# Sigmoid cross-attention followed by a top-one routed mixture-of-experts feed-forward layer

A Trainium2 kernel in raw Bass, and a series of changes to it. Each change is traced through the code, then its result is given.

The kernel normalises 1024 tokens, attends to 77 context keys per batch and adds the residual. A router then picks one of eight experts per token and gives the token a row in one of `NT` = 15 tiles of 128 slots. GpSimd scatters the token rows to `slots_dram`, SP loads them back as `srow` in three parts, and the first `DIRECT` tiles reach `sxnT` sooner through one-hot matmuls into `direct_ps`. For each tile TensorE runs `up` and `down`, ScalarE the GELU, and VectorE `add_b2` and `finish`, with `normalise` and `copy_T` for the tiles from `DIRECT` on; GpSimd scatters the results to `out`. The order between engines comes from hand-written semaphores; in the tile loops their counts stand for tiles taken in a fixed order.

## The inputs

The reference program's inputs, by name, type and shape:

~~~text
x: float32 [2, 512, 128]
ctx_1024: float32 [2, 77, 128]
L0_xattn_Wq: float32 [128, 128]
L0_xattn_bq: float32 [128]
L0_xattn_Wk: float32 [128, 128]
L0_xattn_bk: float32 [128]
L0_xattn_Wv: float32 [128, 128]
L0_xattn_bv: float32 [128]
L0_xattn_Wo: float32 [128, 128]
L0_xattn_bo: float32 [128]
L0_ffn_switch_w: float32 [128, 8]
L0_ffn_switch_b: float32 [8]
L0_ffn_w1: float32 [8, 128, 512]
L0_ffn_b1: float32 [8, 512]
L0_ffn_w2: float32 [8, 512, 128]
L0_ffn_b2: float32 [8, 128]
~~~

## The kernel

This version passes the check below. Parts that the changes do not touch are left out, as marked.

~~~python
from contextlib import ExitStack
import numpy as np
import concourse.bass as bass
from concourse import mybir
P = 128
B, S, D = 2, 512, 128
SK = 77
H, DH = 16, 8
E, F = 8, 512
NTOK = B * S
C = NTOK // P
CB = S // P
G = 4
GD = D // G
HG = H // G
KT = 3
KR = -(-HG * SK // KT)
KC = KT * KR
FC = F // P
NX = C - 1
NT = E + NX
W1, W2 = 0, F
WB = 2 * F
WCOLS = 2 * F + FC
MEAN, RSTD, PROB, TOK = D, D + 1, D + 2, D + 3
ROW = D + 4
EPS = 1e-5
DIRECT = 3
AHEAD = 2
LEAD = 4
KW, KB, QB, IDENT = 0, D, D + G, D + G + 1
KMASK = IDENT + P
KSIGN = KMASK + HG
CTX = KSIGN + 1
NFIRST = CTX + B * SK
QW, VW, OW, RW = 0, D, 2 * D, 3 * D
NSECOND = 3 * D + E
VMASK = 0
DESC = VMASK + KT * P
TRI = DESC + E
JUMP = TRI + E * E
BASE = JUMP + E
TILE_NO = BASE + E
NCONST = TILE_NO + NX
TILES_PER = (1 - 2.0 ** -12) / P
ROUND = 1.5 * 2.0 ** 23
def first_constants():
    p = np.arange(P)
    t = np.zeros((P, P + HG + 1), np.float32)
    t[:, 0:P] = np.eye(P)
    for h in range(HG):
        t[:, P + h] = (p % GD) // DH == h
    t[:, P + HG] = -((p // GD) % 2)
    return t
def constants():
    t = np.zeros((P, NCONST), np.float32)
    p = np.arange(P)
    for k in range(KT):
        for r in range(KR):
            key = k * KR + r
            if key < HG * SK:
                t[r, VMASK + k * P:VMASK + (k + 1) * P] = (p % GD) // DH == key // SK
    e = np.arange(E)
    t[:, DESC:DESC + E] = E - e
    t[:, TRI:TRI + E * E] = P * (e[None, :] < e[:, None]).reshape(-1)
    t[:, JUMP:JUMP + E] = (E - 1) * P - P * e
    t[:, BASE:BASE + E] = P * e
    t[:, TILE_NO:TILE_NO + NX] = P * np.arange(NX)
    return t
def build_program(nc, x, w_first, w_second, rows_1, const, weights, b2, out):
    F32, F32R, BF16, I32 = mybir.dt.float32, mybir.dt.float32r, mybir.dt.bfloat16, mybir.dt.int32
    ALU, ACT, AX = mybir.AluOpType, mybir.ActivationFunctionType, mybir.AxisListType.X
    ctx = ExitStack()
    with ctx:
        def sb(name, shape, dt=F32):
            return ctx.enter_context(nc.sbuf_tensor(name, shape, dt))
        def sem(name):
            return ctx.enter_context(nc.semaphore(name))
# ... lines 79 to 129 left out
        slot = sb("slot", [P, C], I32)
        slot_no = sb("slot_no", [P, DIRECT * P])
        slot_no_i = sb("slot_no_i", [P, DIRECT * P], I32)
        shift2 = sb("shift2", [P, C])
        upto = sb("upto", [1, B, E])
# ... lines 135 to 141 left out
        srow, sxn, sxnT, y_sb, o_sb = (
            shared[:, NT * at:NT * (at + n)].rearrange("p (i n) -> p i n", i=NT)
            for at, n in ((0, ROW), (ROW, D), (ROW + D, P), (ROW + D + P, D), (ROW + 2 * D + P, D)))
        hT = shared[:, NT * (ROW + 3 * D + P):NT * (ROW + 3 * D + P) + 3 * F].rearrange("p (i n) -> p i n", i=3)
        x1n, x1_part = xn, q_part[:, 0]
        one_hot = q_stack[:].rearrange("p b g s -> p (b g) s")
        w_sb = sb("w_sb", [P, NT, WCOLS])
        b2_sb = sb("b2_sb", [P, NT, D])
        pair = [ctx.enter_context(nc.psum_tensor(f"pair{i}", [P, 2, 512], F32)) for i in range(2)]
        bank = [ctx.enter_context(nc.psum_tensor(f"bank{i}", [P, 512], F32)) for i in range(4)]
# ... lines 152 to 164 left out
        mean_ps = pair[1][:, 1, KT * P:KT * P + E]
        h_ps = [pair[1][:, 0, :], pair[1][:, 1, :]]
        direct_ps = bank[0][:, 0:DIRECT * P]
        t_ps = [bank[0], bank[1]]
        f_ps = [bank[2], bank[3]]
        slots_dram = nc.dram_tensor("slots_dram", (NT * P, ROW), F32).ap()
        x_in = [sem(f"x_in{b}") for b in range(B)]
        first_in, second_in, cst_in, brow_in = sem("first_in"), sem("second_in"), sem("cst_in"), sem("brow_in")
        w_in, b2_in = sem("w_in"), sem("b2_in")
        wx_in = [sem(f"wx_in{i}") for i in range(NX)]
        slot_no_ok, shift2_ok, x1n_ok, x1_high_ok = sem("slot_no_ok"), sem("shift2_ok"), sem("x1n_ok"), sem("x1_high_ok")
        x1_low_ok, one_hot_ok, direct_ok, direct_copied = (sem("x1_low_ok"), sem("one_hot_ok"), sem("direct_ok"),
                                                           sem("direct_copied"))
        blank_ok, blanked, stored = sem("blank_ok"), sem("blanked"), sem("stored")
        sent = [sem("sent"), sem("sent_last")]
        srow_in = [sem(f"srow_in{i}") for i in range(3)]
        pool_step, dve_step = sem("pool_step"), sem("dve_step")
        half_ok, heat_ok, ones_ok, sel_zero, tok_ok = (sem("half_ok"), sem("heat_ok"), sem("ones_ok"), sem("sel_zero"),
                                                       sem("tok_ok"))
        wkrep_ok, ctxrep_ok, bvm_ok, tri_ok, sel_ok = (sem("wkrep_ok"), sem("ctxrep_ok"), sem("bvm_ok"),
                                                       sem("tri_ok"), sem("sel_ok"))
        rw_ok = sem("rw_ok")
        aggr_ok, rstd_ok, xn_ok, xT_ok, xT_copied = (sem("aggr_ok"), sem("rstd_ok"), sem("xn_ok"),
                                                     sem("xT_ok"), sem("xT_copied"))
        xb_ok = sem("xb_ok")
        k_ok, kpart_ok, kblk_ok, v_ok, v_read, vblk_ok = (sem("k_ok"), sem("kpart_ok"), sem("kblk_ok"),
                                                          sem("v_ok"), sem("v_read"), sem("vblk_ok"))
        q_ok, qhi_ok, qlo_ok, stack_ok = sem("q_ok"), sem("qhi_ok"), sem("qlo_ok"), sem("stack_ok")
        stacked = [sem(f"stacked{i}") for i in range(2)]
        score_ok, prob_ok, att_ok, att_copied = sem("score_ok"), sem("prob_ok"), sem("att_ok"), sem("att_copied")
        y_ok, x1_ok, aggr2_ok, rstd2_ok = sem("y_ok"), sem("x1_ok"), sem("aggr2_ok"), sem("rstd2_ok")
        x1T_ok, x1T_copied, logit_ok, logit_read = sem("x1T_ok"), sem("x1T_copied"), sem("logit_ok"), sem("logit_read")
        lsub_ok, sig_ok, chosen_ok, rank_ok, rank_read = (sem("lsub_ok"), sem("sig_ok"), sem("chosen_ok"),
                                                          sem("rank_ok"), sem("rank_read"))
        slot_ok, owner_ok, prob_row_ok = sem("slot_ok"), sem("owner_ok"), sem("prob_row_ok")
        sxn_ok, sT_ok, sT_copied, h_ok, gelu_ok, f_ok, f_read, o_ok = (
            sem("sxn_ok"), sem("sT_ok"), sem("sT_copied"), sem("h_ok"), sem("gelu_ok"), sem("f_ok"),
            sem("f_read"), sem("o_ok"))
        units = [(0, t, pr) for pr in range(2) for t in range(KT)] + [(1, t, pr) for t in range(KT) for pr in range(2)]
        ATT_AFTER = {(b, t): 1 + max(n for n, u in enumerate(units) if u[:2] == (b, t)) for b in range(B) for t in range(KT)}
        ACT_STACKS = (0, 2)
        srow_parts = [(DIRECT, DIRECT + LEAD), (0, DIRECT), (DIRECT + LEAD, NT)]
        block = ctx.enter_context(nc.Block())
        @block.sync
        def _(sp):
            xv = x.rearrange("(c p) d -> p c d", p=P)
            sp.dma_start(x_sb[:, 0:CB, :], xv[:, 0:CB, :]).then_inc(x_in[0], 16)
            sp.dma_start(w2nd[:], w_second).then_inc(second_in, 16)
            sp.dma_start(x_sb[:, CB:C, :], xv[:, CB:C, :]).then_inc(x_in[1], 16)
            sp.dma_start(cst[:], const).then_inc(cst_in, 16)
            sp.dma_start(brow[:], rows_1.to_broadcast([P, 2 * D + E])).then_inc(brow_in, 16)
            sp.wait_ge(blank_ok, 2)
            sp.dma_start(slots_dram.rearrange("(n p) r -> p n r", p=P), blank[:].unsqueeze(1).to_broadcast([P, NT, ROW])
                         ).then_inc(blanked, 16)
            for e in range(0, E, 2):
                sp.dma_start(w_sb[:, e:e + 2, :], weights[e:e + 2].rearrange("e p n -> p e n")).then_inc(w_in, 16)
            sp.dma_start(b2_sb[:, 0:E, :], b2.rearrange("e d -> (e d)").unsqueeze(0).to_broadcast([P, E * D])
                         .rearrange("p (e d) -> p e d", e=E)).then_inc(b2_in, 16)
            sp.wait_ge(sent[0], 16 * (CB + 1))
            sp.wait_ge(sent[1], 16 * (CB - 1))
            for i, (a, z) in enumerate(srow_parts):
                sp.dma_start(srow[:, a:z, :], slots_dram[a * P:z * P, :].rearrange("(n p) r -> p n r", p=P)
                             ).then_inc(srow_in[i], 16)
            sp.wait_ge(owner_ok, 1)
            for i in range(NX):
                e = sp.value_load(owner[0:1, i:i + 1], min_val=0, max_val=E - 1)
                sp.dma_start(w_sb[:, E + i, :], weights[bass.ds(e, 1)].rearrange("e p n -> p (e n)")).then_inc(wx_in[i], 16)
                sp.dma_start(b2_sb[:, E + i, :], b2[bass.ds(e, 1)].to_broadcast([P, D])).then_inc(wx_in[i], 16)
        @block.gpsimd
        def _(pool):
            gp = nc.gpsimd
            gp.memset(heat[:], -0.5).then_inc(heat_ok, 1)
            gp.memset(half[:], -0.5).then_inc(half_ok, 1)
            gp.memset(ctxrep[:, :, HG * SK:KC], 0.0).then_inc(ctxrep_ok, 1)
            gp.memset(sel[:].bitcast(F32), 0.0).then_inc(sel_zero, 1)
            gp.memset(blank[:], 0.0).then_inc(blank_ok, 1)
            pool.wait_ge(blank_ok, 1)
            gp.memset(blank[:, TOK:TOK + 1].bitcast(I32), NTOK).then_inc(blank_ok, 1)
            gp.iota(rows[:, :, TOK:TOK + 1].bitcast(I32).rearrange("p c o -> p (c o)"), pattern=[[P, C]], base=0,
                    channel_multiplier=1).then_inc(tok_ok, 1)
            gp.memset(mean_w[:], 1.0 / D).then_inc(ones_ok, 1)
            gp.memset(kblk[:, :, :, HG * SK:KC].bitcast(F32), 0.0).then_inc(kblk_ok, 1)
            gp.memset(tri_bf[:], 1.0).then_inc(tri_ok, 1)
            for b in range(B):
                cs = slice(b * CB, (b + 1) * CB)
                pool.wait_ge(aggr_ok, b + 1)
                gp.tensor_scalar(var_eps[:, cs], ln1[:, cs, 1], EPS, None, ALU.add).then_inc(pool_step, 1)
                pool.wait_ge(pool_step, b + 1)
                if b == 0:
                    pool.wait_ge(half_ok, 1)
                gp.tensor_tensor(rstd1[:, cs], var_eps[:, cs], half[:, cs], ALU.pow).then_inc(rstd_ok, 1)
            pool.wait_ge(tri_ok, 1)
            gp.affine_select(out=tri_bf[:, 0:P], in_=tri_bf[:, 0:P], compare_op=ALU.is_gt, fill=0.0, base=0,
                             pattern=[[1, P]], channel_multiplier=-1).then_inc(tri_ok, 1)
            pool.wait_ge(brow_in, 16)
            pool.wait_ge(cst_in, 16)
            gp.tensor_tensor(bvm[:], cst[0:KR, VMASK:VMASK + KT * P].rearrange("p (t n) -> p t n", t=KT),
                             brow[0:KR, 0:D].unsqueeze(1).to_broadcast([KR, KT, P]), ALU.mult).then_inc(bvm_ok, 1)
            for b in range(B):
                cs = slice(b * CB, (b + 1) * CB)
                pool.wait_ge(xn_ok, (b + 1) * CB)
                gp.tensor_tensor(x_sb[:, cs, :], x_sb[:, cs, :], brow[:, D:2 * D].unsqueeze(1).to_broadcast([P, CB, D]),
                                 ALU.add).then_inc(xb_ok, 1)
            gp.iota(slot_no_i[:], pattern=[[1, DIRECT * P]], base=0, channel_multiplier=0).then_inc(slot_no_ok, 1)
            pool.wait_ge(slot_no_ok, 1)
            gp.tensor_copy(slot_no[:], slot_no_i[:]).then_inc(slot_no_ok, 1)
            for n in range(C // 2):
                cs = slice(2 * n, 2 * n + 2)
                pool.wait_ge(aggr2_ok, n + 1)
                gp.tensor_scalar(var_eps[:, cs], rows[:, cs, RSTD], EPS, None, ALU.add).then_inc(pool_step, 1)
                pool.wait_ge(pool_step, B + n + 1)
                gp.tensor_tensor(rows[:, cs, RSTD], var_eps[:, cs], half[:, cs], ALU.pow).then_inc(rstd2_ok, 1)
            pool.wait_ge(blanked, 16)
            pool.wait_ge(tok_ok, 1)
            for b in range(B):
                pool.wait_ge(rstd2_ok, (b + 1) * CB // 2)
                pool.wait_ge(prob_row_ok, b + 1)
                pool.wait_ge(slot_ok, b + 1)
                for c in range(b * CB, (b + 1) * CB):
                    gp.indirect_dma_start(slots_dram, bass.IndirectOffsetOnAxis(ap=slot[:, c:c + 1], axis=0),
                                          rows[:, c, :], None, bounds_check=NT * P - 1, oob_is_err=False
                                          ).then_inc(sent[c > CB], 16)
            for i in range(NT):
                pool.wait_ge(o_ok, i + 1)
                gp.indirect_dma_start(out, bass.IndirectOffsetOnAxis(ap=srow[:, i, TOK:TOK + 1].bitcast(I32), axis=0),
                                      o_sb[:, i, :], None, bounds_check=NTOK - 1, oob_is_err=False).then_inc(stored, 16)
            pool.wait_ge(stored, 16 * NT)
        @block.vector
        def _(dve):
            v = nc.vector
            steps = [0]
            def note(ins):
                steps[0] += 1
                ins.then_inc(dve_step, 1)
                return steps[0]
            def need(step):
                dve.wait_ge(dve_step, step)
            def done(ins):
                need(note(ins))
            def normalise_first(b):
                dve.wait_ge(rstd_ok, b + 1)
                for c in range(b * CB, (b + 1) * CB):
                    v.tensor_scalar(xn[:, c, :], x_sb[:, c, :], ln1[:, c, 0:1], rstd1[:, c:c + 1],
                                    ALU.subtract, ALU.mult).then_inc(xn_ok, 1)
            def moments(b):
                dve.wait_ge(x_in[b], 16)
                for c in range(b * CB, (b + 1) * CB):
                    ins = v.bn_stats(stats[:, c, :], x_sb[:, c, :])
                done(ins)
                for c in range(b * CB, (b + 1) * CB):
                    ins = v.bn_aggr(ln1[:, c, :], stats[:, c, :])
                ins.then_inc(aggr_ok, 1)
            def split_low(b):
                dve.wait_ge(qhi_ok, b + 1)
                v.scalar_tensor_tensor(q_part[:, b, 1, :], q_ps[:], w1st[:, QB:QB + 1], q_part[:, b, 0, :].bitcast(F32),
                                       ALU.add, ALU.subtract).then_inc(qlo_ok, 1)
            def copy_stack(n):
                dve.wait_ge(stack_ok, n + 1)
                v.tensor_copy(q_stack[:, n // G, n % G, :], stack_ps[n % 2][:]).then_inc(stacked[n % 2], 1)
# ... lines 324 to 342 left out
            def mask_keys(b):
                dve.wait_ge(kpart_ok, 1)
                for h in range(HG):
                    v.tensor_scalar(kblk[:, b, :, h * SK:(h + 1) * SK], kb[:, b], w1st[:, KMASK + h:KMASK + h + 1], None,
                                    ALU.mult).then_inc(kblk_ok, 1)
# ... lines 348 to 357 left out
            def add_value_bias(b):
                dve.wait_ge(v_read, B)
                dve.wait_ge(bvm_ok, 1)
                v.tensor_tensor(vblk[:, b].rearrange("p t n -> p (t n)"), vtmp[:, b, :],
                                bvm[:].rearrange("p t n -> p (t n)"), ALU.add).then_inc(vblk_ok, 1)
# ... lines 363 to 372 left out
            def add_residual(n):
                dve.wait_ge(y_ok, CB)
                dve.wait_ge(xb_ok, 1)
                v.tensor_tensor(rows[:, n, 0:D], y_ps[0][n], x_sb[:, n, :], ALU.add).then_inc(x1_ok, 1)
            def x1_stats(n):
                dve.wait_ge(x1_ok, n + 1)
                return v.bn_stats(stats[:, n, :], rows[:, n, 0:D])
            def x1_moments(n):
                for m in (n, n + 1):
                    ins = v.bn_aggr(rows[:, m, MEAN:RSTD + 1], stats[:, m, :])
                ins.then_inc(aggr2_ok, 1)
            bc = [P, CB, E]
            rows_of = [slice(b * CB, (b + 1) * CB) for b in range(B)]
            def choose(b):
                cs = rows_of[b]
                dve.wait_ge(logit_ok, CB * (b + 1))
                dve.wait_ge(rstd2_ok, (b + 1) * CB // 2)
                v.tensor_tensor(logit[:, cs, :], logit_ps[b][:, 0:CB * E].rearrange("p (c e) -> p c e", c=CB),
                                rows[:, cs, RSTD:RSTD + 1].to_broadcast(bc), ALU.mult).then_inc(logit_read, 1)
                dve.wait_ge(logit_read, b + 1)
                done(v.tensor_tensor(logit[:, cs, :], logit[:, cs, :],
                                     brow[:, 2 * D:2 * D + E].unsqueeze(1).to_broadcast(bc), ALU.add))
                done(v.tensor_reduce(lmax[:, cs], logit[:, cs, :], AX, ALU.max))
                big = lmax[:, cs].unsqueeze(2).to_broadcast(bc)
                store_shift(b)
                is_big = note(v.tensor_tensor(eq[:, cs, :], logit[:, cs, :], big, ALU.is_equal))
                v.tensor_tensor(lsub[:, cs, :], logit[:, cs, :], big, ALU.subtract).then_inc(lsub_ok, 1)
                need(is_big)
                done(v.tensor_tensor(eq[:, cs, :], eq[:, cs, :], cst[:, DESC:DESC + E].unsqueeze(1).to_broadcast(bc), ALU.mult))
                done(v.tensor_reduce(first[:, cs], eq[:, cs, :], AX, ALU.max))
                v.tensor_tensor(chosen[:, cs, :], eq[:, cs, :], first[:, cs].unsqueeze(2).to_broadcast(bc),
                                ALU.is_equal).then_inc(chosen_ok, 1)
            def prob_reciprocal(b):
                dve.wait_ge(sig_ok, 2 * (b + 1))
                return note(v.reciprocal(lexp[:, rows_of[b], :], sig[:, 1, rows_of[b], :]))
            def prob_exp(b):
                cs = rows_of[b]
                return note(v.tensor_tensor(lexp[:, cs, :], lexp[:, cs, :], sig[:, 0, cs, :], ALU.mult))
            def prob_sum(b):
                return note(v.tensor_reduce(lsum[:, rows_of[b]], lexp[:, rows_of[b], :], AX, ALU.add))
            def prob_store(b):
                v.reciprocal(rows[:, rows_of[b], PROB], lsum[:, rows_of[b]]).then_inc(prob_row_ok, 1)
            def tiles_before(b):
                return note(v.scalar_tensor_tensor(
                    before[:], rounded[:, b, :].unsqueeze(1).to_broadcast([P, E, E]), ROUND,
                    cst[:, TRI:TRI + E * E].rearrange("p (e f) -> p e f", e=E), ALU.subtract, ALU.mult))
            def sum_before(b):
                return note(v.tensor_reduce(opened[:, b, :], before[:], AX, ALU.add))
            def in_slots(b):
                return note(v.tensor_scalar(extra[:, b, :], rounded[:, b, :], ROUND, float(P), ALU.subtract, ALU.mult))
            def store_slots(b, s8):
                with nc.allow_low_precision(reason="slot numbers are whole and small"):
                    v.tensor_reduce(slot[:, rows_of[b]], s8, AX, ALU.add).then_inc(slot_ok, 1)
                return note(v.tensor_reduce(slotf[:, rows_of[b]], s8, AX, ALU.add))
            def store_shift(b):
                cs = rows_of[b]
                v.scalar_tensor_tensor(shift2[:, cs], rows[:, cs, MEAN], -1.0, rows[:, cs, RSTD], ALU.mult, ALU.mult
                                       ).then_inc(shift2_ok, 1)
            def low_part():
                dve.wait_ge(x1_high_ok, 1)
                v.tensor_tensor(x1_part[:, 1, :], x1n[:, rows_of[1], :].rearrange("p c d -> p (c d)"),
                                x1_part[:, 0, :].bitcast(F32), ALU.subtract).then_inc(x1_low_ok, 1)
            def mark_slots(n):
                if n == 0:
                    dve.wait_ge(slot_no_ok, 2)
                v.tensor_scalar(one_hot[:, n, 0:DIRECT * P], slot_no[:], slotf[:, n:n + 1], None, ALU.is_equal).then_inc(one_hot_ok, 1)
            base4 = cst[:, BASE:BASE + E].unsqueeze(1).to_broadcast(bc)
            dve.wait_ge(att_ok, 1)
# ... lines 441 to 459 left out
            exp_ok = prob_exp(0)
            dve.wait_ge(rank_ok, 1)
            step = note(v.tensor_scalar(rounded[:, 0, :], count_ps[0], TILES_PER, ROUND, ALU.mult, ALU.add))
            need(exp_ok)
            sum_ok = prob_sum(0)
            need(step)
            step = tiles_before(0)
            based = note(v.tensor_tensor(s8, rank_ps[0], base4, ALU.add))
            need(sum_ok)
            prob_store(0)
            need(step)
            step = sum_before(0)
            v.scalar_tensor_tensor(late[:], rank_ps[0], P - 0.5, chosen[:, rows_of[0], :], ALU.is_gt, ALU.mult
                                   ).then_inc(rank_read, 1)
            need(step)
            step = note(v.tensor_tensor(jump[:, 0, :], opened[:, 0, :], cst[:, JUMP:JUMP + E], ALU.add))
            s_ok = note(v.tensor_tensor(s8, s8, chosen[:, rows_of[0], :], ALU.mult))
            dve.wait_ge(rank_read, 1)
            need(step)
            step = note(v.tensor_tensor(late[:], late[:], jump[:, 0, :].unsqueeze(1).to_broadcast(bc), ALU.mult))
            extra_ok = in_slots(0)
            need(step)
            step = note(v.tensor_tensor(s8, s8, late[:], ALU.add))
            need(extra_ok)
            need(step)
            slots0_ok = store_slots(0, s8)
            x1_stats(CB)
            pair_ok = note(x1_stats(CB + 1))
            x1_stats(CB + 2)
            need(pair_ok)
            x1_moments(CB)
            done(x1_stats(CB + 3))
            x1_moments(CB + 2)
            v.tensor_scalar(thresh1[:], extra[:, 0, :], P - 0.5, None, ALU.add)
            note(v.tensor_tensor(total[:], opened[:, 0, E - 1:E], extra[:, 0, E - 1:E], ALU.add))
            note(v.tensor_tensor(adjust[:], opened[:, 0, :], extra[:, 0, :], ALU.add))
            step = note(v.tensor_scalar(round1[:], extra[:, 0, :], -1.0 / P, ROUND, ALU.mult, ALU.add))
            need(step)
            v.tensor_copy(upto[:, 0, :], adjust[0:1, :])
            step = note(v.tensor_scalar(opened[:, 0, :], adjust[:], total[:], -1.0, ALU.subtract, ALU.mult))
            need(slots0_ok)
            for n in range(CB - 1):
                mark_slots(n)
            choose(1)
            cs = rows_of[1]
            s8 = slot8[:, cs, :]
            need(prob_reciprocal(1))
            exp_ok = prob_exp(1)
            dve.wait_ge(rank_ok, 2)
            step = note(v.scalar_tensor_tensor(rounded[:, 1, :], count_ps[1], TILES_PER, round1[:], ALU.mult, ALU.add))
            is_late = note(v.tensor_tensor(late[:], rank_ps[1], thresh1[:].unsqueeze(1).to_broadcast(bc), ALU.is_gt))
            need(step)
            step = tiles_before(1)
            s_ok = note(v.scalar_tensor_tensor(s8, rank_ps[1], P - 0.5, jump[:, 0, :].unsqueeze(1).to_broadcast(bc),
                                               ALU.is_gt, ALU.mult))
            need(step)
            step = sum_before(1)
            need(s_ok)
            s_ok = note(v.tensor_tensor(s8, s8, rank_ps[1], ALU.add))
            need(step)
            step = note(v.tensor_tensor(jump[:, 1, :], opened[:, 1, :], opened[:, 0, :], ALU.add))
            is_late = note(v.tensor_tensor(late[:], late[:], chosen[:, cs, :], ALU.mult))
            need(s_ok)
            s_ok = note(v.tensor_tensor(s8, s8, base4, ALU.add))
            need(is_late)
            step = note(v.tensor_tensor(late[:], late[:], jump[:, 1, :].unsqueeze(1).to_broadcast(bc), ALU.mult))
            need(s_ok)
            s_ok = note(v.tensor_tensor(s8, s8, chosen[:, cs, :], ALU.mult))
            sum_ok = prob_sum(1)
            need(s_ok)
            step = note(v.tensor_tensor(s8, s8, late[:], ALU.add))
            need(sum_ok)
            prob_store(1)
            need(step)
            slots1_ok = store_slots(1, s8)
            mark_slots(CB - 1)
            low_part()
            need(slots1_ok)
            for n in range(CB, C):
                mark_slots(n)
            need(in_slots(1))
            done(v.tensor_tensor(upto[:, 1, :], opened[0:1, 1, :], extra[0:1, 1, :], ALU.add))
            done(v.tensor_scalar(upto[:, 1, :], upto[:, 1, :], total[0:1, :], None, ALU.add))
            done(v.tensor_tensor(cmp_t[:], upto[:].unsqueeze(2).to_broadcast([1, B, NX, E]),
                                 cst[0:1, TILE_NO:TILE_NO + NX].unsqueeze(1).unsqueeze(3).to_broadcast([1, B, NX, E]), ALU.is_le))
            done(v.tensor_reduce(owner_f[:], cmp_t[:], AX, ALU.add))
            done(v.scalar_tensor_tensor(owner_s[:], owner_f[:, 0, :], E - 0.5, owner_f[:, 0, :], ALU.is_lt, ALU.mult))
            done(v.tensor_tensor(owner_s[:], owner_s[:], owner_f[:, 1, :], ALU.add))
            v.tensor_scalar(owner[:], owner_s[:], float(E - 1), None, ALU.min).then_inc(owner_ok, 1)
            def srow_arrived(i):
                for n, (a, z) in enumerate(srow_parts):
                    if i == a:
                        dve.wait_ge(srow_in[n], 16)
            def normalise(i):
                srow_arrived(i)
                v.tensor_scalar(sxn[:, i, :], srow[:, i, 0:D], srow[:, i, MEAN:MEAN + 1], srow[:, i, RSTD:RSTD + 1],
                                ALU.subtract, ALU.mult).then_inc(sxn_ok, 1)
            def copy_T(i):
                dve.wait_ge(sT_ok, i - DIRECT + 1)
                v.tensor_copy(sxnT[:, i, :], t_ps[i % 2][:, 0:P]).then_inc(sT_copied, 1)
            def add_b2(i):
                dve.wait_ge(f_ok, i + 1)
                if i == 0:
                    dve.wait_ge(b2_in, 16)
                if i >= E:
                    dve.wait_ge(wx_in[i - E], 32)
                v.tensor_tensor(y_sb[:, i, :], f_ps[i % 2][:, 0:D], b2_sb[:, i, :], ALU.add).then_inc(f_read, 1)
            def finish(i):
                if i < DIRECT:
                    srow_arrived(i)
                dve.wait_ge(f_read, i + 1)
                v.scalar_tensor_tensor(o_sb[:, i, :], y_sb[:, i, :], srow[:, i, PROB:PROB + 1], srow[:, i, 0:D],
                                       ALU.mult, ALU.add).then_inc(o_ok, 1)
            add_b2(0)
            for i in range(DIRECT, DIRECT + LEAD):
                normalise(i)
            for i in range(1, DIRECT - 1):
                add_b2(i)
            for i in range(AHEAD):
                copy_T(DIRECT + i)
            for i in range(DIRECT - 1):
                finish(i)
            for i in range(DIRECT - 1, NT):
                if i >= DIRECT and i + AHEAD < NT:
                    copy_T(i + AHEAD)
                if i + 1 + LEAD < NT:
                    normalise(i + 1 + LEAD)
                add_b2(i)
                finish(i)
        @block.scalar
        def _(act):
            a = nc.scalar
            act.dma_start(w1st[:], w_first).then_inc(first_in, 16)
            act.wait_ge(half_ok, 1)
            a.activation(warm[:, 0:1], half[:, 0:1], ACT.Sigmoid)
            act.wait_ge(first_in, 16)
            a.copy(wkrep[:], w1st[:, KW:KW + D].rearrange("p (g d) -> p g d", g=G).unsqueeze(2).to_broadcast([P, G, 4, GD])
                   ).then_inc(wkrep_ok, 1)
            for b in range(B):
                a.copy(ctxrep[:, b, 0:HG * SK].rearrange("p (h k) -> p h k", h=HG),
                       w1st[:, CTX + b * SK:CTX + (b + 1) * SK].unsqueeze(1).to_broadcast([P, HG, SK])).then_inc(ctxrep_ok, 1)
            def split_high(b):
                act.wait_ge(q_ok, b + 1)
                a.activation(q_part[:, b, 0, :], q_ps[:], ACT.Identity, bias=w1st[:, QB:QB + 1]).then_inc(qhi_ok, 1)
            def copy_stack(n):
                act.wait_ge(stack_ok, n + 1)
                a.copy(q_stack[:, n // G, n % G, :], stack_ps[n % 2][:]).then_inc(stacked[n % 2], 1)
            def sigmoid(n):
                b, t, pr = units[n]
                act.wait_ge(score_ok, n + 1)
                a.activation(probs[:, b, t, 2 * pr:2 * pr + 2, :], pair[n % 2][0:KR, :, :], ACT.Sigmoid,
                             scale=float(DH) ** -0.5).then_inc(prob_ok, 1)
            def copy_x1T(b):
                for c in range(CB):
                    act.wait_ge(x1T_ok, b * CB + c + 1)
                    a.copy(xnT[:, b, c * P:(c + 1) * P], x1T_ps[b][c]).then_inc(x1T_copied, 1)
            def router_sigmoids(b):
                cs = slice(b * CB, (b + 1) * CB)
                act.wait_ge(lsub_ok, b + 1)
                for k, sign in enumerate((1.0, -1.0)):
                    a.activation(sig[:, k, cs, :], lsub[:, cs, :], ACT.Sigmoid, scale=sign).then_inc(sig_ok, 1)
            act.wait_ge(xT_ok, 1)
            a.copy(xnT[:, 0, :], xT_ps[0][:]).then_inc(xT_copied, 1)
            split_high(0)
            copy_stack(ACT_STACKS[0])
            for n in range(len(units)):
                sigmoid(n)
                if n == 0:
                    copy_stack(ACT_STACKS[1])
                if n == 2:
                    split_high(1)
            def normalise_x1(b):
                act.wait_ge(shift2_ok, b + 1)
                for n in range(b * CB, (b + 1) * CB):
                    a.activation(x1n[:, n, :], rows[:, n, 0:D], ACT.Identity, scale=rows[:, n, RSTD:RSTD + 1],
                                 bias=shift2[:, n:n + 1]).then_inc(x1n_ok, 1)
            router_sigmoids(0)
            act.wait_ge(att_ok, B)
            for c in range(CB):
                a.copy(attT[:, 1, c * P:(c + 1) * P], att_ps[1][:, c * P:(c + 1) * P]).then_inc(att_copied, 1)
            for n in range(CB, C):
                act.wait_ge(y_ok, n + 1)
                a.copy(rows[:, n, 0:D], y_ps[1][n - CB]).then_inc(x1_ok, 1)
            copy_x1T(1)
            normalise_x1(0)
            router_sigmoids(1)
            normalise_x1(1)
            act.wait_ge(x1n_ok, C)
            a.activation(x1_part[:, 0, :], x1n[:, CB:C, :].rearrange("p c d -> p (c d)"), ACT.Copy).then_inc(x1_high_ok, 1)
            a.activation(warm[:, 1:2], half[:, 0:1], ACT.Gelu_apprx_tanh)
            act.wait_ge(direct_ok, 1)
            for i in range(DIRECT):
                a.copy(sxnT[:, i, :], direct_ps[:, i * P:(i + 1) * P]).then_inc(direct_copied, 1)
            for i in range(NT):
                act.wait_ge(h_ok, i + 1)
                if i >= 3:
                    act.wait_ge(f_ok, i - 2)
                if i >= E:
                    act.wait_ge(wx_in[i - E], 32)
                for k in range(FC):
                    a.activation(hT[:, i % 3, k * P:(k + 1) * P], h_ps[i % 2][:, k * P:(k + 1) * P], ACT.Gelu_apprx_tanh,
                                 bias=w_sb[:, i, WB + k:WB + k + 1]).then_inc(gelu_ok, 1)
        @block.tensor
        def _(pe):
            mm, tr = nc.tensor.matmul, nc.tensor.transpose
            ident = w1st[:, IDENT:IDENT + P]
            ones_bf = tri_bf[:, P:2 * P]
            def all_stacked(last):
                for par in range(2):
                    if (n := (last + 2 - par) // 2) > 0:
                        pe.wait_ge(stacked[par], n)
            def transpose_x(b):
                for c in range(CB):
                    pe.wait_ge(xn_ok, b * CB + c + 1)
                    ins = tr(xT_ps[b][:, c * P:(c + 1) * P], xn[:, b * CB + c, :], ident)
                ins.then_inc(xT_ok, 1)
            def project_q(b):
                pe.wait_ge(xT_copied, b + 1)
                pe.wait_ge(second_in, 16)
                if b:
                    pe.wait_ge(qlo_ok, b)
                mm(q_ps[:], w2nd[:, QW:QW + D], xnT[:, b, :], start=True, stop=True).then_inc(q_ok, 1)
# ... lines 682 to 693 left out
            def score(n):
                b, t, pr = units[n]
                if n == 0:
                    pe.wait_ge(kblk_ok, 1 + HG)
                if b and units[n - 1][0] == 0:
                    pe.wait_ge(kblk_ok, 1 + HG * B)
                if n == 1:
# ... lines 701 to 720 left out
            def project_out(b, cs):
                for c in cs:
                    if b == 0:
                        all_stacked(2 * G - 1)
                    pe.wait_ge(att_copied, b * CB + c + 1)
                    mm(y_ps[b][c], attT[:, b, c * P:(c + 1) * P], w2nd[:, OW:OW + D], start=(b == 0), stop=True
                       ).then_inc(y_ok, 1)
            def start_residual(cs):
                for c in cs:
                    (x1T_held, logit_held, score_held, score_held)[c]()
                    pe.wait_ge(xb_ok, B)
                    mm(y_ps[1][c], ident, x_sb[:, CB + c, :], start=True, stop=False)
            def x1T_held():
                pe.wait_ge(x1T_copied, CB)
            def logit_held():
                pe.wait_ge(logit_read, 1)
            def score_held():
                pe.wait_ge(prob_ok, len(units))
# ... lines 739 to 781 left out
            def keep_warm(bank_free, n):
                for _ in range(n):
                    mm(bank_free, heat[:, 0:P], heat[:], start=True, stop=True)
# ... lines 785 to 793 left out
            def project_v(b):
                for t in range(KT):
                    ins = mm(v_ps[0:KR, b, t * P:(t + 1) * P], ctxrep[:, b, t * KR:(t + 1) * KR], w2nd[:, VW:VW + D],
                             start=True, stop=True)
                return ins
# ... lines 799 to 846 left out
            def send_direct(n):
                pe.wait_ge(one_hot_ok, n + 1)
                if n < CB:
                    pe.wait_ge(x1n_ok, n + 1)
                    if n == 0:
                        pe.wait_ge(rank_read, 1)
                    return mm(direct_ps, x1n[:, n, :], one_hot[:, n, 0:DIRECT * P].bitcast(F32), start=(n == 0), stop=False)
                pe.wait_ge(x1_low_ok, 1)
                for k in range(2):
                    ins = mm(direct_ps, x1_part[:, k, (n - CB) * P:(n - CB + 1) * P], one_hot[:, n, 0:DIRECT * P],
                             start=False, stop=(n == C - 1 and k == 1))
                return ins
            for n in range(CB - 1):
                send_direct(n)
            rank(1)
            keep_warm(bank[3][:], 4)
            for n in range(CB - 1, C):
                ins = send_direct(n)
            ins.then_inc(direct_ok, 1)
            def transpose_slots(i):
                pe.wait_ge(sxn_ok, i - DIRECT + 1)
                if i >= DIRECT + 2:
                    pe.wait_ge(sT_copied, i - DIRECT - 1)
                elif i == DIRECT:
                    pe.wait_ge(direct_copied, DIRECT)
                tr(t_ps[i % 2][:, 0:P], sxn[:, i, :], ident).then_inc(sT_ok, 1)
            def up(i):
                if i < DIRECT:
                    pe.wait_ge(direct_copied, i + 1)
                else:
                    pe.wait_ge(sT_copied, i - DIRECT + 1)
                if i == 0:
                    pe.wait_ge(w_in, 16 * E // 2)
                if i >= E:
                    pe.wait_ge(wx_in[i - E], 32)
                if i >= 2:
                    pe.wait_ge(gelu_ok, FC * (i - 1))
                for k in range(FC):
                    ins = mm(h_ps[i % 2][:, k * P:(k + 1) * P], w_sb[:, i, W1 + k * P:W1 + (k + 1) * P], sxnT[:, i, :],
                             start=True, stop=True)
                ins.then_inc(h_ok, 1)
            def down(i):
                if i >= 2:
                    pe.wait_ge(f_read, i - 1)
                for k in range(FC):
                    pe.wait_ge(gelu_ok, FC * i + k + 1)
                    ins = mm(f_ps[i % 2][:, 0:D], hT[:, i % 3, k * P:(k + 1) * P], w_sb[:, i, W2 + k * D:W2 + (k + 1) * D],
                             start=(k == 0), stop=(k == FC - 1))
                ins.then_inc(f_ok, 1)
            for i in range(NT):
                up(i)
                if i >= DIRECT and i + AHEAD < NT:
                    transpose_slots(i + AHEAD)
                if i >= 1:
                    down(i - 1)
                if i == DIRECT - 1:
                    for j in range(AHEAD):
                        transpose_slots(DIRECT + j)
            down(NT - 1)
def kernel(x, ctx_1024, L0_xattn_Wq, L0_xattn_bq, L0_xattn_Wk, L0_xattn_bk, L0_xattn_Wv, L0_xattn_bv, L0_xattn_Wo,
           L0_xattn_bo, L0_ffn_switch_w, L0_ffn_switch_b, L0_ffn_w1, L0_ffn_b1, L0_ffn_w2, L0_ffn_b2):
    import concourse.bacc as bacc
    from concourse.bass_utils import run_bass_kernel_spmd
    a = np.asarray
    cat = np.concatenate
    w1, w2, b1 = a(L0_ffn_w1), a(L0_ffn_w2), a(L0_ffn_b1)
    arrays = {
        "tokens": a(x).reshape(NTOK, D),
        "w_first": cat([a(L0_xattn_Wk).T, np.tile(a(L0_xattn_bk).reshape(G, 1, GD), (1, 4, 1)).reshape(G, P).T,
                        a(L0_xattn_bq).reshape(D, 1), first_constants(), a(ctx_1024).reshape(B * SK, D).T], axis=1),
        "w_second": cat([a(L0_xattn_Wq).T, a(L0_xattn_Wv).T, a(L0_xattn_Wo).T, a(L0_ffn_switch_w)], axis=1),
        "bias_row": cat([a(L0_xattn_bv), a(L0_xattn_bo), a(L0_ffn_switch_b)]).reshape(1, 2 * D + E),
        "const": constants(),
        "weights": cat([w1, w2.reshape(E, FC, P, D).transpose(0, 2, 1, 3).reshape(E, P, F),
                        b1.reshape(E, FC, P).transpose(0, 2, 1)], axis=2),
        "b2": a(L0_ffn_b2),
    }
    arrays = {k: np.ascontiguousarray(v) for k, v in arrays.items()}
    nc = bacc.Bacc("TRN2", target_bir_lowering=False, num_devices=1)
    aps = [nc.dram_tensor(k, v.shape, mybir.dt.from_np(v.dtype), kind="ExternalInput").ap() for k, v in arrays.items()]
    out = nc.dram_tensor("result", (NTOK, D), mybir.dt.float32, kind="ExternalOutput").ap()
    build_program(nc, *aps, out)
    r = run_bass_kernel_spmd(nc, [arrays], core_ids=[0])
    return r.results[0]["result"].reshape(B, S, D)
~~~

## The check

Each version is built for the chip and then run in the instruction-level simulator with its race detector on. The run must end, and the outputs must be finite and agree with the reference within bounds. A version can fail by a data race (a PSUM bank conflict among them), a semaphore race, a deadlock, NaN or inf, wrong values, a read of memory that it has not written, or a refusal by the build. The simulator fills memory that was never written with NaN and refuses most reads of bytes that still belong to an earlier tile.

## Change 1, to the kernel above

~~~diff
--- before.py
+++ after.py
@@ -27,7 +27,7 @@
 EPS = 1e-5
 DIRECT = 3
 AHEAD = 2
-LEAD = 4
+LEAD = 3
 KW, KB, QB, IDENT = 0, D, D + G, D + G + 1
 KMASK = IDENT + P
 KSIGN = KMASK + HG
@@ -203,7 +203,7 @@
         units = [(0, t, pr) for pr in range(2) for t in range(KT)] + [(1, t, pr) for t in range(KT) for pr in range(2)]
         ATT_AFTER = {(b, t): 1 + max(n for n, u in enumerate(units) if u[:2] == (b, t)) for b in range(B) for t in range(KT)}
         ACT_STACKS = (0, 2)
-        srow_parts = [(DIRECT, DIRECT + LEAD), (0, DIRECT), (DIRECT + LEAD, NT)]
+        srow_parts = [(DIRECT, DIRECT + 3), (0, DIRECT), (DIRECT + 3, NT)]
         block = ctx.enter_context(nc.Block())
         @block.sync
         def _(sp):
@@ -573,17 +573,14 @@
             add_b2(0)
             for i in range(DIRECT, DIRECT + LEAD):
                 normalise(i)
-            for i in range(1, DIRECT - 1):
-                add_b2(i)
-            for i in range(AHEAD):
-                copy_T(DIRECT + i)
-            for i in range(DIRECT - 1):
-                finish(i)
-            for i in range(DIRECT - 1, NT):
-                if i >= DIRECT and i + AHEAD < NT:
+            add_b2(1)
+            finish(0)
+            finish(1)
+            for i in range(2, NT):
+                if i + AHEAD < NT:
                     copy_T(i + AHEAD)
-                if i + 1 + LEAD < NT:
-                    normalise(i + 1 + LEAD)
+                if i + AHEAD + LEAD < NT:
+                    normalise(i + AHEAD + LEAD)
                 add_b2(i)
                 finish(i)
         @block.scalar
@@ -895,13 +892,10 @@
                 ins.then_inc(f_ok, 1)
             for i in range(NT):
                 up(i)
-                if i >= DIRECT and i + AHEAD < NT:
+                if DIRECT <= i + AHEAD < NT:
                     transpose_slots(i + AHEAD)
                 if i >= 1:
                     down(i - 1)
-                if i == DIRECT - 1:
-                    for j in range(AHEAD):
-                        transpose_slots(DIRECT + j)
             down(NT - 1)
 def kernel(x, ctx_1024, L0_xattn_Wq, L0_xattn_bq, L0_xattn_Wk, L0_xattn_bk, L0_xattn_Wv, L0_xattn_bv, L0_xattn_Wo,
            L0_xattn_bo, L0_ffn_switch_w, L0_ffn_switch_b, L0_ffn_w1, L0_ffn_b1, L0_ffn_w2, L0_ffn_b2):
~~~

LEAD becomes 3, srow_parts is written with the literal 3, the vector engine's tile loop is rewritten to start at 2 after finish(0) and finish(1), and the tensor engine issues transpose_slots(i + AHEAD) inside its main loop. Two things are to be checked: whether copy_T fills sxnT for every tile that up reads after the DIRECT ones, and whether normalise fills sxn for every tile that transpose_slots reads.

The loop `for i in range(2, NT):` calls `copy_T(i + AHEAD)`, so the tiles copied are 4 to 14. `up(3)` reads `sxnT[:, 3, :]`, which no call fills; that is one fault.

The first `normalise` calls take 3, 4 and 5, and `normalise(i + AHEAD + LEAD)` starts at 2 + 2 + 3 = 7. Tile 6 of `sxn` is never filled, a second fault. Both lie inside or behind the vector engine's tile work, which opens with `add_b2(0)`.

That opening call runs `dve.wait_ge(f_ok, i + 1)`, so it needs `f_ok` at 1. On the tensor engine pass 1 now meets `if DIRECT <= i + AHEAD < NT:` with 1 + 2 = 3, so `transpose_slots(3)` stands between `up(1)` and `down(0)`. It waits for `sxn_ok` at 1, which `normalise(3)` gives, behind `add_b2(0)`. `f_ok` reaches 1 only in `down(0)`, behind `transpose_slots(3)`. Both counts stay at 0, neither engine moves, and the two missing tiles are never reached.

Verdict: it deadlocks.

Result: the version deadlocked.

~~~text
DeadlockException: Deadlock detected!
simulate(): machine quiescent with 9 timeline(s) still parked — deadlock:
  Core 0: PE waits for DVE, DVE waits for PE.
  Core 0: PE is stuck at I-1258 (EventSemaphore, just before kernel.py:869): sxn_ok (Sem182) is 0 and must be >= 1. DVE I-613 (TensorScalarPtr, kernel.py:555) would add 1, but comes 2 instructions after I-610, where DVE is stuck; 10 more instructions would add to it.
  Core 0: DVE is stuck at I-610 (EventSemaphore, just before kernel.py:566): f_ok (Sem187) is 0 and must be >= 1. PE I-1267 (Matmult, kernel.py:890) would add 1, but comes 5 instructions after I-1258, where PE is stuck; 14 more instructions would add to it.
[cut]
~~~

## Change 2, to the kernel above

~~~diff
--- before.py
+++ after.py
@@ -203,7 +203,7 @@
         units = [(0, t, pr) for pr in range(2) for t in range(KT)] + [(1, t, pr) for t in range(KT) for pr in range(2)]
         ATT_AFTER = {(b, t): 1 + max(n for n, u in enumerate(units) if u[:2] == (b, t)) for b in range(B) for t in range(KT)}
         ACT_STACKS = (0, 2)
-        srow_parts = [(DIRECT, DIRECT + LEAD), (0, DIRECT), (DIRECT + LEAD, NT)]
+        srow_parts = [(DIRECT, DIRECT + 3), (0, DIRECT), (DIRECT + 3, NT)]
         block = ctx.enter_context(nc.Block())
         @block.sync
         def _(sp):
~~~

The boundaries in srow_parts are written with the literal 3 in place of LEAD, which stays 4, so tile 6 moves from the first part to the last. Two things are to be checked: whether srow_arrived waits on the right srow_in before the first read of each part of srow, and whether the wait inside normalise(6) can be met where it now stands.

With the literal, the parts are tiles 3 to 5 on `srow_in[0]`, 0 to 2 on `srow_in[1]` and 6 to 14 on `srow_in[2]`, so all 15 tiles are loaded once. `srow_arrived(i)` waits where `i == a`, that is at 3, 0 and 6. On the vector engine `normalise(3)` leads the first part, `finish(0)` leads 0 to 2, and `normalise(6)` leads 6 to 14. GpSimd reads `srow` only after `o_ok`, which `finish` raises behind those waits. Each part's first reader therefore waits for its full 16.

`normalise(6)` is the last of the four calls between `add_b2(0)` and `add_b2(1)`. SP issues all three loads in one loop, ahead of `sp.wait_ge(owner_ok, 1)`, after `sent[0]` at 80 (five scatters) and `sent[1]` at 48 (three). Those scatters wait for `prob_row_ok` and `slot_ok`, which `prob_store` and `store_slots` raise before the tile loop. Nothing behind `normalise(6)` feeds this chain, so its wait is met.

Verdict: it passes the check.

Result: the version passed the check.

## Change 3, to the kernel above

~~~diff
--- before.py
+++ after.py
@@ -498,8 +498,8 @@
             v.tensor_copy(upto[:, 0, :], adjust[0:1, :])
             step = note(v.tensor_scalar(opened[:, 0, :], adjust[:], total[:], -1.0, ALU.subtract, ALU.mult))
             need(slots0_ok)
-            for n in range(CB - 1):
-                mark_slots(n)
+            mark_slots(0)
+            mark_slots(1)
             choose(1)
             cs = rows_of[1]
             s8 = slot8[:, cs, :]
~~~

The loop of mark_slots over range(CB - 1) ahead of choose(1) is replaced by mark_slots(0) and mark_slots(1). Two things are to be checked: whether every row of one_hot that send_direct reads has been written by its own mark_slots call, and whether one_hot_ok reaches each count that send_direct awaits before the vector engine's wait for rank_ok at 2 depends on it.

The calls left are `mark_slots(0)`, `mark_slots(1)`, then `mark_slots(CB - 1)`, which is 3, and 4 to 7 from `for n in range(CB, C):`. `one_hot[:, 2]`, a view of `q_stack`, has no call of its own, yet `send_direct(2)` would multiply by it. There are seven increments of `one_hot_ok`, while `send_direct(7)` waits for 8.

An earlier wait decides. The tensor engine runs `send_direct(0)`, `(1)` and `(2)` ahead of `rank(1)`, and `pe.wait_ge(one_hot_ok, n + 1)` asks for 3 at `n` = 2. Ahead of `choose(1)` the vector engine gives only 2. Its third increment is `mark_slots(CB - 1)`, which stands behind `dve.wait_ge(rank_ok, 2)` and the reads of `rank_ps[1]` and `count_ps[1]`.

Those ranks are the work of `rank(1)`, which the tensor engine cannot reach past `send_direct(2)`. The vector engine waits for the ranks, the tensor engine for the third mark, and both stop. The unmarked row 2 is never read, because its own reader is the one parked.

Verdict: it deadlocks.

Result: the version deadlocked.

~~~text
DeadlockException: Deadlock detected!
simulate(): machine quiescent with 29 timeline(s) still parked — deadlock:
  core 0 I-1203: parked on SemWait { wait: SyncWait { sync_type: semaphore, id: 120, ant_name: Some("one_hot_ok"), wait_mode: sem_ge_imm, wait_value: Some(3), wait_reg: None }, receive_overhead_ns: 12 }
  core 0 I-272: parked on SemWait { wait: SyncWait { sync_type: semaphore, id: 181, ant_name: Some("prob_row_ok"), wait_mode: sem_ge_imm, wait_value: Some(2), wait_reg: None }, receive_overhead_ns: 8 }
  core 0 I-559: parked on SemWait { wait: SyncWait { sync_type: semaphore, id: 177, ant_name: Some("rank_ok"), wait_mode: sem_ge_imm, wait_value: Some(2), wait_reg: None }, receive_overhead_ns: 7 }
[cut]
~~~

## Change 4, to the kernel above

~~~diff
--- before.py
+++ after.py
@@ -570,21 +570,19 @@
                 dve.wait_ge(f_read, i + 1)
                 v.scalar_tensor_tensor(o_sb[:, i, :], y_sb[:, i, :], srow[:, i, PROB:PROB + 1], srow[:, i, 0:D],
                                        ALU.mult, ALU.add).then_inc(o_ok, 1)
-            add_b2(0)
+            for i in range(DIRECT - AHEAD):
+                add_b2(i)
             for i in range(DIRECT, DIRECT + LEAD):
                 normalise(i)
-            for i in range(1, DIRECT - 1):
+            for i in range(DIRECT - AHEAD, NT):
+                if i + AHEAD < NT:
+                    copy_T(i + AHEAD)
+                if i + AHEAD + LEAD < NT:
+                    normalise(i + AHEAD + LEAD)
                 add_b2(i)
-            for i in range(AHEAD):
-                copy_T(DIRECT + i)
-            for i in range(DIRECT - 1):
-                finish(i)
-            for i in range(DIRECT - 1, NT):
-                if i >= DIRECT and i + AHEAD < NT:
-                    copy_T(i + AHEAD)
-                if i + 1 + LEAD < NT:
-                    normalise(i + 1 + LEAD)
-                add_b2(i)
+                if i == DIRECT - AHEAD:
+                    for j in range(i):
+                        finish(j)
                 finish(i)
         @block.scalar
         def _(act):
~~~

The vector engine's tile loop now starts at DIRECT - AHEAD, with copy_T, normalise and add_b2 in each pass, and finish(0) follows add_b2(1). Two things are to be checked: whether copy_T(DIRECT) ahead of add_b2(1) waits only for work the tensor engine can reach, and whether copy_T and normalise take each tile once and in order, so sT_copied and sxn_ok count the right tiles.

`copy_T(3)` in pass 1 waits for `sT_ok` at 1, which `transpose_slots(3)` gives at the end of the tensor engine's pass 2. Ahead of it stand `up(0)` to `up(2)`, needing `direct_copied` up to 3 and `gelu_ok` at 4, and `down(0)` and `down(1)`, needing `gelu_ok` up to 8 and no `f_read`. ScalarE asks for `f_ok` only from tile 3. The transpose itself needs `sxn_ok` at 1, and `normalise(3)` is already past. Nothing on that path needs `add_b2(1)`.

The loop's `copy_T(i + AHEAD)` takes 3 to 14. `normalise` takes 3 to 6, then 7 to 14 from `i + AHEAD + LEAD`. Each is twelve tiles, once and in order, so count k on `sT_copied` or `sxn_ok` means tile k + 2. From pass 3 the tensor engine's `up(i)` and `transpose_slots(i + 2)` both need `sT_copied` at i - 2, given by vector pass i - 2; that pass's own `add_b2(i - 2)` needs `down(i - 2)`, issued in tensor pass i - 1. From vector pass 3, `copy_T(i + 2)` waits for tensor pass i and `add_b2(i)` for tensor pass i + 1; that pass asks the vector engine for nothing later than pass i - 1, so the loops advance.

Verdict: it passes the check.

Result: the version passed the check.

## Change 5, on top of change 4

~~~diff
--- before.py
+++ after.py
@@ -570,19 +570,18 @@
                 dve.wait_ge(f_read, i + 1)
                 v.scalar_tensor_tensor(o_sb[:, i, :], y_sb[:, i, :], srow[:, i, PROB:PROB + 1], srow[:, i, 0:D],
                                        ALU.mult, ALU.add).then_inc(o_ok, 1)
-            for i in range(DIRECT - AHEAD):
-                add_b2(i)
+            add_b2(0)
             for i in range(DIRECT, DIRECT + LEAD):
                 normalise(i)
-            for i in range(DIRECT - AHEAD, NT):
+            add_b2(1)
+            finish(0)
+            finish(1)
+            for i in range(2, NT):
                 if i + AHEAD < NT:
                     copy_T(i + AHEAD)
                 if i + AHEAD + LEAD < NT:
                     normalise(i + AHEAD + LEAD)
                 add_b2(i)
-                if i == DIRECT - AHEAD:
-                    for j in range(i):
-                        finish(j)
                 finish(i)
         @block.scalar
         def _(act):
~~~

The vector engine now runs add_b2(1), finish(0) and finish(1) after the first normalise calls, and its loop of copy_T, normalise, add_b2 and finish starts at 2. Two things are to be checked: whether the normalise calls together fill sxn for every tile from DIRECT to NT - 1, and whether the copy_T calls fill sxnT for each of those tiles and bring sT_copied to the counts up awaits.

The first `normalise` calls take tiles 3 to 6. The loop starts at 2, and `normalise(i + AHEAD + LEAD)` begins at 2 + 2 + 4 = 8. Tile 7 has no call, though `transpose_slots(7)` reads it in the tensor engine's pass 5. The missing call also held the only wait for `srow_in[2]`, whose part starts at 7, so `normalise(8)` reads its `srow` tile with nothing ordering it behind the load.

`copy_T(i + AHEAD)` begins at 4, so no printed line writes tile 3 of `sxnT`. `copy_T(4)` waits for `sT_ok` at 2, which `transpose_slots(3)` and `(4)` give, and raises `sT_copied` to 1. `up(3)` waits for exactly `i - DIRECT + 1` = 1. The count meant for tile 3 is supplied by tile 4, and the matmul takes `sxnT[:, 3, :]`, a slice of `shared` that its copy never filled.

`up(3)` and `normalise(8)` both follow `copy_T(4)`, two passes ahead of `transpose_slots(7)`. `srow` and `sxnT` are both slices of `shared`, and neither read has its write ordered before it.

Verdict: it reads memory that it has not written, or goes out of bounds.

Result: the version read memory that it had not written, or went out of bounds.

~~~text
RuntimeError: Attempt to read data for sbuf tensor shared (id: 67) accessed memory that's partially uninitialized
~~~
